# Sharing the one-hot construction of the edge count between VectorE and ScalarE

A Trainium2 kernel in raw Bass, reviewed for correctness before it was run.

## The reference

~~~python
import numpy as np
import jax
import jax.numpy as jnp
def _softmax(x, axis=-1):
    return jax.nn.softmax(x, axis=axis)
def _gelu(x):
    return jax.nn.gelu(x, approximate=True)
def _silu(x):
    return jax.nn.silu(x)
def _sigmoid(x):
    return jax.nn.sigmoid(x)
def _layernorm(x, axis=-1, eps=1e-05):
    m = jnp.mean(x, axis=axis, keepdims=True)
    v = jnp.var(x, axis=axis, keepdims=True)
    return (x - m) / jnp.sqrt(v + eps)
def _scatter_add(tgt, idx, src, axis=0):
    return tgt.at[idx].add(src)
def _segment_sum(src, seg, n):
    return jax.ops.segment_sum(src, seg, n)
kernel_name = 'mk_gnn_preln_d4_gnn_r8_7be420'
def setup_inputs(seed: int=0):
    np.random.seed(seed)
    _w = jnp.asarray
    def _rec_inputs():
        import jax
        import jax.numpy as jnp
        _gk = jax.random.key(seed)
        x = -0.000202 + 1 * jax.random.normal(jax.random.fold_in(_gk, 1), (12500, 64), jnp.float32)
        src = jax.random.randint(jax.random.fold_in(_gk, 2), (200000,), 0, 12500, jnp.int32)
        dst = jnp.minimum((12500 * jax.random.uniform(jax.random.fold_in(_gk, 3), (200000,)) ** 2.0).astype(jnp.int32), 99999)
        _o = jnp.argsort(dst, stable=True)
        src = src[_o]
        dst = dst[_o]
        return (x, src, dst)
    x, src, dst = _rec_inputs()
    def _L0_gnn_setup():
        import jax, jax.numpy as jnp
        import numpy as np
        N = 12500
        D = 64
        H = 128
        E = 200000
        key = jax.random.key(seed)
        k_nodes, k_edges, k_w1, k_w2 = jax.random.split(key, 4)
        nodes = jax.random.normal(k_nodes, (N, D), dtype=jnp.float32)
        edges = jax.random.randint(k_edges, (E, 2), 0, N, dtype=jnp.int32)
        W1 = jax.random.normal(k_w1, (2 * D, H), dtype=jnp.float32) * (1.0 / np.sqrt(2 * D))
        b1 = jnp.zeros((H,), dtype=jnp.float32)
        W2 = jax.random.normal(k_w2, (H, D), dtype=jnp.float32) * (1.0 / np.sqrt(H))
        b2 = jnp.zeros((D,), dtype=jnp.float32)
        return {'nodes': nodes, 'edges': edges, 'W1': W1, 'b1': b1, 'W2': W2, 'b2': b2}
    _L0_gnn_all = _L0_gnn_setup()
    _L0_gnn_in = {k: v for k, v in _L0_gnn_all.items() if k in ('W1', 'b1', 'W2', 'b2')}
    del _L0_gnn_all
    def _L1_gnn_setup():
        import jax, jax.numpy as jnp
        import numpy as np
        N_NODES = 12500
        N_EDGES = 125000
        D = 64
        def _graph_conv(h, src, dst, n, W_root, W_rel, b):
            agg = jax.ops.segment_sum(h[src], dst, num_segments=n)
            return h @ W_root.T + agg @ W_rel.T + b
        key = jax.random.key(seed)
        ks = jax.random.split(key, 8)
        s = 1.0 / np.sqrt(D)
        x = jax.random.normal(ks[0], (N_NODES, D), dtype=jnp.float32)
        edge_index = jax.random.randint(ks[1], (2, N_EDGES), 0, N_NODES, dtype=jnp.int64)
        W1_root = jax.random.uniform(ks[2], (D, D), jnp.float32, -s, s)
        W1_rel = jax.random.uniform(ks[3], (D, D), jnp.float32, -s, s)
        b1 = jax.random.uniform(ks[4], (D,), jnp.float32, -s, s)
        W2_root = jax.random.uniform(ks[5], (D, D), jnp.float32, -s, s)
        W2_rel = jax.random.uniform(ks[6], (D, D), jnp.float32, -s, s)
        b2 = jax.random.uniform(ks[7], (D,), jnp.float32, -s, s)
        return {'x': x, 'edge_index': edge_index, 'dropout': 0, 'W1_root': W1_root, 'W1_rel': W1_rel, 'b1': b1, 'W2_root': W2_root, 'W2_rel': W2_rel, 'b2': b2}
    _L1_gnn_all = _L1_gnn_setup()
    _L1_gnn_in = {k: v for k, v in _L1_gnn_all.items() if k in ('W1_root', 'W1_rel', 'b1', 'W2_root', 'W2_rel', 'b2')}
    del _L1_gnn_all
    def _L2_gnn_setup():
        import jax, jax.numpy as jnp
        import numpy as np
        N_NODES = 6250
        N_EDGES = 100000
        D_IN = 64
        D_OUT = 64
        ALPHA = 0.5
        def _dir_norm_spmm(x, row, col, n):
            ones = jnp.ones(row.shape[0], dtype=x.dtype)
            out_deg = jax.ops.segment_sum(ones, row, num_segments=n)
            in_deg = jax.ops.segment_sum(ones, col, num_segments=n)
            dinv_out = jnp.where(out_deg > 0, jax.lax.rsqrt(jnp.maximum(out_deg, 1.0)), 0.0)
            dinv_in = jnp.where(in_deg > 0, jax.lax.rsqrt(jnp.maximum(in_deg, 1.0)), 0.0)
            w = dinv_out[row] * dinv_in[col]
            msgs = w[:, None] * x[col]
            return jax.ops.segment_sum(msgs, row, num_segments=n)
        key = jax.random.key(seed)
        k1, k2, k3, k4, k5, k6 = jax.random.split(key, 6)
        x = jax.random.normal(k1, (N_NODES, D_IN), dtype=jnp.float32)
        edge_index = jax.random.randint(k2, (2, N_EDGES), 0, N_NODES, dtype=jnp.int64)
        s = 1.0 / np.sqrt(D_IN)
        W_src = jax.random.uniform(k3, (D_IN, D_OUT), dtype=jnp.float32, minval=-s, maxval=s)
        b_src = jax.random.uniform(k4, (D_OUT,), dtype=jnp.float32, minval=-s, maxval=s)
        W_dst = jax.random.uniform(k5, (D_IN, D_OUT), dtype=jnp.float32, minval=-s, maxval=s)
        b_dst = jax.random.uniform(k6, (D_OUT,), dtype=jnp.float32, minval=-s, maxval=s)
        return {'x': x, 'edge_index': edge_index, 'W_src': W_src, 'b_src': b_src, 'W_dst': W_dst, 'b_dst': b_dst}
    _L2_gnn_all = _L2_gnn_setup()
    _L2_gnn_in = {k: v for k, v in _L2_gnn_all.items() if k in ('W_src', 'b_src', 'W_dst', 'b_dst')}
    del _L2_gnn_all
    def _L3_gnn_setup():
        import jax, jax.numpy as jnp
        import numpy as np
        N_NODES = 12500
        N_EDGES = 200000
        IN_DIM = 64
        OUT_DIM = 64
        T_STEPS = 4
        W_SCALE = 0.01
        key = jax.random.key(seed)
        k0, k1, k2, k3, k4, k5 = jax.random.split(key, 6)
        Xv = jax.random.normal(k0, (N_NODES, IN_DIM), dtype=jnp.float32)
        edge_index = jax.random.randint(k1, (2, N_EDGES), 0, N_NODES, dtype=jnp.int64)
        W1 = jax.random.normal(k2, (OUT_DIM, IN_DIM), dtype=jnp.float32) * W_SCALE
        W2 = jax.random.normal(k3, (OUT_DIM, OUT_DIM), dtype=jnp.float32) * W_SCALE
        W3 = jax.random.normal(k4, (OUT_DIM, OUT_DIM), dtype=jnp.float32) * W_SCALE
        W4 = jax.random.normal(k5, (OUT_DIM, 1), dtype=jnp.float32) * W_SCALE
        return {'Xv': Xv, 'edge_index': edge_index, 'W1': W1, 'W2': W2, 'W3': W3, 'W4': W4}
    _L3_gnn_all = _L3_gnn_setup()
    _L3_gnn_in = {k: v for k, v in _L3_gnn_all.items() if k in ('W1', 'W2', 'W3', 'W4')}
    del _L3_gnn_all
    return {'x': x, 'src': src, 'dst': dst, 'L0_gnn_W1': _L0_gnn_in['W1'], 'L0_gnn_b1': _L0_gnn_in['b1'], 'L0_gnn_W2': _L0_gnn_in['W2'], 'L0_gnn_b2': _L0_gnn_in['b2'], 'L1_gnn_W1_root': _L1_gnn_in['W1_root'], 'L1_gnn_W1_rel': _L1_gnn_in['W1_rel'], 'L1_gnn_b1': _L1_gnn_in['b1'], 'L1_gnn_W2_root': _L1_gnn_in['W2_root'], 'L1_gnn_W2_rel': _L1_gnn_in['W2_rel'], 'L1_gnn_b2': _L1_gnn_in['b2'], 'L2_gnn_W_src': _L2_gnn_in['W_src'], 'L2_gnn_b_src': _L2_gnn_in['b_src'], 'L2_gnn_W_dst': _L2_gnn_in['W_dst'], 'L2_gnn_b_dst': _L2_gnn_in['b_dst'], 'L3_gnn_W1': _L3_gnn_in['W1'], 'L3_gnn_W2': _L3_gnn_in['W2'], 'L3_gnn_W3': _L3_gnn_in['W3'], 'L3_gnn_W4': _L3_gnn_in['W4']}
def reference(x, src, dst, L0_gnn_W1, L0_gnn_b1, L0_gnn_W2, L0_gnn_b2, L1_gnn_W1_root, L1_gnn_W1_rel, L1_gnn_b1, L1_gnn_W2_root, L1_gnn_W2_rel, L1_gnn_b2, L2_gnn_W_src, L2_gnn_b_src, L2_gnn_W_dst, L2_gnn_b_dst, L3_gnn_W1, L3_gnn_W2, L3_gnn_W3, L3_gnn_W4):
    import jax
    import jax.numpy as jnp
    def _L0_gnn_ref(nodes, edges, W1, b1, W2, b2):
        import jax, jax.numpy as jnp
        import numpy as np
        N = 12500
        D = 64
        H = 128
        E = 200000
        i = edges[:, 0]
        j = edges[:, 1]
        h_i = nodes[i]
        h_j = nodes[j]
        def mlp(x):
            return jax.nn.relu(x @ W1 + b1) @ W2 + b2
        m_ij = mlp(jnp.concatenate([h_i, h_j], axis=-1))
        m_ji = mlp(jnp.concatenate([h_j, h_i], axis=-1))
        out = nodes + jax.ops.segment_sum(m_ij, i, num_segments=N) + jax.ops.segment_sum(m_ji, j, num_segments=N)
        return out
    def _L1_gnn_ref(x, edge_index, dropout, W1_root, W1_rel, b1, W2_root, W2_rel, b2):
        import jax, jax.numpy as jnp
        import numpy as np
        N_NODES = 12500
        N_EDGES = 125000
        D = 64
        def _graph_conv(h, src, dst, n, W_root, W_rel, b):
            agg = jax.ops.segment_sum(h[src], dst, num_segments=n)
            return h @ W_root.T + agg @ W_rel.T + b
        n = x.shape[0]
        src, dst = (edge_index[0], edge_index[1])
        h = jax.nn.relu(_graph_conv(x, src, dst, n, W1_root, W1_rel, b1))
        out = jax.nn.relu(_graph_conv(h, src, dst, n, W2_root, W2_rel, b2))
        return out
    def _L2_gnn_ref(x, edge_index, W_src, b_src, W_dst, b_dst):
        import jax, jax.numpy as jnp
        import numpy as np
        N_NODES = 6250
        N_EDGES = 100000
        D_IN = 64
        D_OUT = 64
        ALPHA = 0.5
        def _dir_norm_spmm(x, row, col, n):
            ones = jnp.ones(row.shape[0], dtype=x.dtype)
            out_deg = jax.ops.segment_sum(ones, row, num_segments=n)
            in_deg = jax.ops.segment_sum(ones, col, num_segments=n)
            dinv_out = jnp.where(out_deg > 0, jax.lax.rsqrt(jnp.maximum(out_deg, 1.0)), 0.0)
            dinv_in = jnp.where(in_deg > 0, jax.lax.rsqrt(jnp.maximum(in_deg, 1.0)), 0.0)
            w = dinv_out[row] * dinv_in[col]
            msgs = w[:, None] * x[col]
            return jax.ops.segment_sum(msgs, row, num_segments=n)
        row, col = (edge_index[0], edge_index[1])
        n = x.shape[0]
        adj_norm_x = _dir_norm_spmm(x, row, col, n)
        adj_t_norm_x = _dir_norm_spmm(x, col, row, n)
        out = ALPHA * (adj_norm_x @ W_src + b_src) + (1.0 - ALPHA) * (adj_t_norm_x @ W_dst + b_dst)
        return out
    def _L3_gnn_ref(Xv, edge_index, W1, W2, W3, W4):
        import jax, jax.numpy as jnp
        import numpy as np
        N_NODES = 12500
        N_EDGES = 200000
        IN_DIM = 64
        OUT_DIM = 64
        T_STEPS = 4
        W_SCALE = 0.01
        n = Xv.shape[0]
        row = edge_index[0]
        col = edge_index[1]
        deg = jax.ops.segment_sum(jnp.ones(row.shape, Xv.dtype), row, num_segments=n)
        w4 = W4[:, 0]
        v3 = deg[:, None] * jax.nn.relu(w4)[None, :] @ W3.T
        base = Xv @ W1.T + v3
        emb = jnp.zeros((n, W1.shape[0]), Xv.dtype)
        for _ in range(T_STEPS):
            neigh = jax.ops.segment_sum(emb[col], row, num_segments=n)
            emb = jax.nn.relu(base + neigh @ W2.T)
        return emb
    edge_index = jnp.stack([src, dst])
    edge_index_t = jnp.stack([src, dst], axis=1)
    h = jnp.maximum(_layernorm(x, axis=-1), 0.0)
    x = x + _L0_gnn_ref(h, edge_index_t, L0_gnn_W1, L0_gnn_b1, L0_gnn_W2, L0_gnn_b2)
    h = jnp.maximum(_layernorm(x, axis=-1), 0.0)
    x = x + _L1_gnn_ref(h, edge_index, 0, L1_gnn_W1_root, L1_gnn_W1_rel, L1_gnn_b1, L1_gnn_W2_root, L1_gnn_W2_rel, L1_gnn_b2)
    h = jnp.maximum(_layernorm(x, axis=-1), 0.0)
    x = x + _L2_gnn_ref(h, edge_index, L2_gnn_W_src, L2_gnn_b_src, L2_gnn_W_dst, L2_gnn_b_dst)
    h = jnp.maximum(_layernorm(x, axis=-1), 0.0)
    x = x + _L3_gnn_ref(h, edge_index, L3_gnn_W1, L3_gnn_W2, L3_gnn_W3, L3_gnn_W4)
    return x
_drawn_inputs = setup_inputs
def setup_inputs(seed=0):
    import zlib
    import numpy as np
    out = dict(_drawn_inputs(seed))
    spreads = {'L0_gnn_b1': (0.0, 0.1), 'L0_gnn_b2': (0.0, 0.1)}
    factors = {'L1_gnn_b1': 4.966,
     'L1_gnn_b2': 30.759,
     'L2_gnn_W_src': 8.0,
     'L2_gnn_b_src': 64.0,
     'L2_gnn_W_dst': 8.0,
     'L2_gnn_b_dst': 64.0,
     'L3_gnn_W1': 8.0,
     'L3_gnn_W2': 8.0,
     'L3_gnn_W3': 8.0,
     'L3_gnn_W4': 8.0}
    for name, (base, spread) in spreads.items():
        noise = np.random.default_rng([zlib.crc32(name.encode()), seed]).standard_normal(out[name].shape)
        drawn = base * np.exp(spread * noise) if base else spread * noise
        out[name] = jnp.asarray(drawn.astype(out[name].dtype))
    for name, factor in factors.items():
        out[name] = (out[name] * factor).astype(out[name].dtype)
    return out
~~~

## The kernel before

This version passed the check below.

Parts that the change does not touch are left out, as marked.

~~~python
import concourse.bass as bass
from concourse import mybir
from contextlib import ExitStack
F32 = mybir.dt.float32
BF16 = mybir.dt.bfloat16
I32 = mybir.dt.int32
ALU = mybir.AluOpType
ACT = mybir.ActivationFunctionType
AX = mybir.AxisListType
P = 128
N = 12500
D = 64
H = 128
E = 200000
GROUP = 17
BUFS = 4
AHEAD = BUFS - 1
EDGE_COLS = 1564
ROUNDS = EDGE_COLS // (BUFS * GROUP)
EDGES = P * EDGE_COLS
LAST_EDGES = E - (P - 1) * EDGE_COLS
NODE_COLS = (N + P - 1) // P
NODES = P * NODE_COLS
LAST_NODES = N - (NODE_COLS - 1) * P
NO_NODE = P * P - 1
CHUNK = 7
CHUNK_PAIRS = NODE_COLS // (2 * CHUNK)
DIGIT_BITS = 7
TILES = EDGES // P
BLOCKS = (TILES + P - 1) // P
LAST_TILES = TILES - (BLOCKS - 1) * P
LOW_AT, HIGH_AT, TURN_AT = 3, 8, 12
EPS = 1e-5
assert EDGE_COLS == BUFS * GROUP * ROUNDS and EDGES >= E and 0 < LAST_EDGES <= EDGE_COLS
assert NODE_COLS == 2 * CHUNK * CHUNK_PAIRS
class Link:
    def __init__(self, eng, sem):
        self.eng, self.sem, self.before, self.n = eng, sem, 0, 0
    def __call__(self, ins):
        self.n += 1
        ins.then_inc(self.sem, 1)
        self.eng.wait_ge(self.sem, self.before + self.n)
    def start_loop(self):
        self.done, self.n = self.before + self.n, 0
    def iteration(self, i, steps):
        self.before, self.n = self.done + i * steps, 0
    def end_loop(self, rounds, steps):
        assert self.n == steps, (self.n, steps)
        self.before, self.n = self.done + rounds * steps, 0
class Scope:
    def __init__(self, nc, ctx, prefix):
        self.nc, self.ctx, self.prefix, self.sems = nc, ctx, prefix, []
    def sb(self, name, shape, dtype):
        return self.ctx.enter_context(self.nc.sbuf_tensor(self.prefix + name, shape, dtype))
    def ps(self, name, shape, dtype):
        return self.ctx.enter_context(self.nc.psum_tensor(self.prefix + name, shape, dtype))
    def sem(self, name):
        if not self.sems:
            self.ctx.callback(self.clear)
        self.sems.append(self.nc.alloc_semaphore(self.prefix + name))
        return self.sems[-1]
    def clear(self):
        self.nc.clear_and_free_semaphores(self.sems)
        self.nc.all_engine_barrier()
def part_wait(eng):
    eng.nop(nofuse=True)
def wait_if(eng, sem, value):
    if not (isinstance(value, int) and value <= 0):
        eng.wait_ge(sem, value)
def run_rounds(eng, rounds, body):
    body(0)
    with eng.Fori(1, rounds - 1) as i:
        body(i)
    body(rounds - 1)
def rows(ap):
    return bass.IndirectOffsetOnAxis(ap=ap, axis=0)
class Constants:
    def __init__(self, s):
        self.row = s.sb("row", [P, P], F32)
        self.row_b = s.sb("row_b", [P, P], BF16)
        self.part = s.sb("part", [P, 1], F32)
        self.part_start = s.sb("part_start", [P, 1], F32)
# ... lines 83 to 86 left out
        self.after = s.sb("after", [P, P], F32)
        self.ones = s.sb("ones", [P, P], F32)
        self.eps = s.sb("eps", [P, 1], F32)
class Nodes:
# ... lines 91 to 96 left out
class EdgeColumns:
    def __init__(self, s, other_low, other_high):
        self.key_col = s.sb("key_col", [P, TILES], F32)
        self.payload = s.sb("payload", [P, TILES, 2], I32)
        self.low = [s.sb("low", [P, TILES], BF16), other_low]
        self.high = [s.sb("high", [P, TILES], BF16), other_high]
class Order:
    def __init__(self, s, side):
# ... lines 105 to 122 left out
def constants(nc, cst):
    with ExitStack() as ctx:
# ... lines 125 to 136 left out
        def _(dve):
            link = Link(dve, link_sem)
            dve.wait_ge(iota_done, 3)
            nc.vector.tensor_copy(cst.row[:, :], row_i[:, :])
            nc.vector.tensor_copy(cst.row_b[:, :], row_i[:, :])
            nc.vector.tensor_copy(cst.part_start[:, :], pos_i[:, :])
            link(nc.vector.tensor_copy(cst.part[:, :], part_i[:, :]))
# ... lines 144 to 148 left out
            nc.vector.memset(cst.eps[:, :], EPS)
            link(nc.vector.memset(cst.ones[:, :], 1.0))
def load_edges(nc, cst, name, raw, keys, others, key_rows):
    with ExitStack() as ctx:
        s = Scope(nc, ctx, name)
        tiles_i = [s.sb(f"tiles_i{k}", [P, BLOCKS, P], I32) for k in range(2)]
        tiles_f = [s.sb(f"tiles_f{k}", [P, BLOCKS, P], F32) for k in range(2)]
        col_i = s.sb("col_i", [P, TILES], I32)
        digit_i = s.sb("digit_i", [P, TILES], I32)
        table_row = s.sb("table_row", [P, TILES], F32)
        turned = s.ps("turned", [P, BLOCKS, P], F32)
        padded, loaded, converted = s.sem("padded"), s.sem("loaded"), s.sem("converted")
# ... lines 161 to 173 left out
        @block.scalar
        def _(act):
            load(act, 1, others)
        @block.gpsimd
        def _(pool):
            for k in range(2):
                pool.memset(tiles_i[k][:, BLOCKS - 1, :], NO_NODE).then_inc(padded, 1)
        @block.sync
        def _(sp):
            load(sp, 0, keys)
            sp.wait_ge(converted, 2)
            sp.dma_start(key_rows[0:(BLOCKS - 1) * P * P].rearrange("(b g p) -> g b p", b=BLOCKS - 1, p=P),
                         tiles_f[0][:, 0:BLOCKS - 1, :]).then_inc(rows_stored, 16)
            sp.dma_start(key_rows[(BLOCKS - 1) * P * P:EDGES].rearrange("(g p) -> g p", p=P),
                         tiles_f[0][0:LAST_TILES, BLOCKS - 1, :]).then_inc(rows_stored, 16)
            sp.wait_ge(rows_stored, 32)
        @block.tensor
        def _(pe):
            for k in range(2):
                pe.wait_ge(converted, 2)
                if k == 1:
                    pe.wait_ge(read_done, 1)
                for b in range(BLOCKS):
                    g = P if b < BLOCKS - 1 else LAST_TILES
                    last = nc.tensor.transpose(turned[:, b, 0:g], tiles_f[k][0:g, b, :], cst.ident[0:g, 0:g])
                last.then_inc(turned_done, 1)
        @block.vector
        def _(dve):
            link = Link(dve, link_sem)
            dve.wait_ge(loaded, 96)
            for k in range(2):
                nc.vector.tensor_copy(tiles_f[k][:, :, :], tiles_i[k][:, :, :]).then_inc(converted, 1)
            flat = turned[:, :, :].rearrange("p b g -> p (b g)")[:, 0:TILES]
            for k in range(2):
                dve.wait_ge(turned_done, k + 1)
                if k == 0:
                    nc.vector.tensor_copy(raw.key_col[:, :], flat)
                nc.vector.tensor_copy(col_i[:, :], flat).then_inc(read_done, 1)
                dve.wait_ge(read_done, k + 1)
                if k == 0:
                    nc.vector.tensor_copy(raw.payload[:, :, 0], col_i[:, :])
                for digit, op, by in ((raw.low[k], ALU.bitwise_and, P - 1),
                                      (raw.high[k], ALU.logical_shift_right, DIGIT_BITS)):
                    link(nc.vector.tensor_scalar(digit_i[:, :], col_i[:, :], by, None, op))
                    link(nc.vector.tensor_copy(digit[:, :], digit_i[:, :]))
            link(nc.vector.scalar_tensor_tensor(out=table_row[:, :], in0=raw.low[1][:, :], scalar=float(NODE_COLS),
                                                in1=raw.high[1][:, :], op0=ALU.mult, op1=ALU.add))
            link(nc.vector.tensor_scalar(raw.payload[:, :, 1], table_row[:, :], float(NODES - 1), None, ALU.min))
def one_hot(nc, cst, out, digit, width):
    shape = [P, GROUP, width]
    return nc.vector.tensor_tensor(out, cst.row_b[:, 0:width].unsqueeze(1).to_broadcast(shape),
                             digit.unsqueeze(2).to_broadcast(shape), ALU.is_equal)
def count_edges(nc, cst, low, high, o):
    with ExitStack() as ctx:
        s = Scope(nc, ctx, "cnt_")
        one_low = s.sb("one_low", [P, 2, GROUP, P], BF16)
        one_high = s.sb("one_high", [P, 2, GROUP, NODE_COLS], BF16)
        zero_b = s.sb("zero_b", [P, P], BF16)
        counted = s.ps("counted", [P, NODE_COLS], F32)
        hot_ready, hot_free, zeroed, sums_done = s.sem("hot_ready"), s.sem("hot_free"), s.sem("zeroed"), s.sem("sums")
        block = ctx.enter_context(nc.Block())
        rounds = TILES // (2 * GROUP)
        @block.vector
        def _(dve):
            nc.vector.memset(zero_b[:, :], 0.0).then_inc(zeroed, 1)
            def round_(i):
                for b in range(2):
                    wait_if(dve, hot_free, i * 2 + b - 1)
                    at = bass.ds((i * 2 + b) * GROUP, GROUP)
                    one_hot(nc, cst, one_low[:, b, :, :], low[:, at], P)
                    one_hot(nc, cst, one_high[:, b, :, :], high[:, at], NODE_COLS).then_inc(hot_ready, 1)
            run_rounds(dve, rounds, round_)
            dve.wait_ge(sums_done, 1)
            nc.vector.tensor_copy(o.count[:, :], counted[:, :])
        @block.tensor
        def _(pe):
            pe.wait_ge(zeroed, 1)
            nc.tensor.matmul(counted[:, :], zero_b[:, :], zero_b[:, 0:NODE_COLS], start=True, stop=False)
            def round_(i):
                for b in range(2):
                    pe.wait_ge(hot_ready, i * 2 + b + 1)
                    for u in range(GROUP):
                        last = nc.tensor.matmul(counted[:, :], one_low[:, b, u, :], one_high[:, b, u, :],
                                                start=False, stop=False)
                    last.then_inc(hot_free, 1)
            run_rounds(pe, rounds, round_)
            nc.tensor.matmul(counted[:, :], zero_b[:, :], zero_b[:, 0:NODE_COLS], start=False, stop=True).then_inc(sums_done, 1)
def place_nodes(nc, cst, name, o):
    with ExitStack() as ctx:
        s = Scope(nc, ctx, name)
        total = s.sb("total", [P, NODE_COLS], F32)
        col_end = s.sb("col_end", [P, NODE_COLS], F32)
        has = s.sb("has", [P, NODE_COLS], F32)
        work = s.sb("work", [P, NODE_COLS], F32)
        root = s.sb("root", [P, NODE_COLS], F32)
        within = s.ps("within", [P, NODE_COLS], F32)
        totals = s.ps("totals", [P, NODE_COLS], F32)
        degree_ready, root_done, prefix_done, link_sem = s.sem("degree"), s.sem("root"), s.sem("prefix"), s.sem("link")
        block = ctx.enter_context(nc.Block())
        @block.tensor
        def _(pe):
            nc.tensor.matmul(within[:, :], cst.up_to[:, :], o.count[:, :], start=True, stop=True)
            nc.tensor.matmul(totals[:, :], cst.ones[:, :], o.count[:, :], start=True, stop=True).then_inc(prefix_done, 1)
        @block.scalar
        def _(act):
            act.wait_ge(degree_ready, 1)
            nc.scalar.activation(root[:, :], o.inv_root[:, :], ACT.Sqrt).then_inc(root_done, 1)
        @block.vector
        def _(dve):
            link = Link(dve, link_sem)
            nc.vector.tensor_scalar(o.inv_root[:, :], o.count[:, :], 1.0, None, ALU.max).then_inc(degree_ready, 1)
            link(nc.vector.tensor_scalar(has[:, :], o.count[:, :], 0.0, None, ALU.is_gt))
            dve.wait_ge(prefix_done, 1)
            link(nc.vector.tensor_copy(total[:, :], totals[:, :]))
            link(nc.vector.tensor_tensor_scan(out=col_end[:, :], data0=cst.ones[:, 0:NODE_COLS], data1=total[:, :],
                                              initial=0.0, op0=ALU.mult, op1=ALU.add))
            link(nc.vector.tensor_tensor(col_end[:, :], col_end[:, :], total[:, :], ALU.subtract))
            link(nc.vector.tensor_tensor(work[:, :], col_end[:, :], within[:, :], ALU.add))
            link(nc.vector.tensor_tensor(o.start[:, :], work[:, :], o.count[:, :], ALU.subtract))
            link(nc.vector.tensor_scalar(work[:, :], work[:, :], -1.0 - EDGES, None, ALU.add))
            link(nc.vector.tensor_tensor(work[:, :], work[:, :], has[:, :], ALU.mult))
            link(nc.vector.tensor_scalar(o.end_row[:, :], work[:, :], float(EDGES), None, ALU.add))
            link(nc.vector.tensor_scalar(work[:, :], o.start[:, :], -float(EDGES), None, ALU.add))
            link(nc.vector.tensor_tensor(work[:, :], work[:, :], has[:, :], ALU.mult))
            link(nc.vector.tensor_scalar(o.start_row[:, :], work[:, :], float(EDGES), None, ALU.add))
            dve.wait_ge(root_done, 1)
            link(nc.vector.reciprocal(o.inv_root[:, :], root[:, :]))
            link(nc.vector.tensor_tensor(o.inv_root[:, :], o.inv_root[:, :], has[:, :], ALU.mult))
def sort_edges(nc, cst, name, raw, nodes, key_rows, sorted_edges, fills=(), states=()):
    with ExitStack() as ctx:
        s = Scope(nc, ctx, name)
        keys = s.sb("keys", [P, 2, GROUP, P], F32)
        one_low = s.sb("one_low", [P, 2, GROUP, P], BF16)
        one_high = s.sb("one_high", [P, 2, GROUP, NODE_COLS], BF16)
        low_t = s.sb("low_t", [P, 2, GROUP, P], F32)
        place = s.sb("place", [P, 2, NODE_COLS], F32)
# ... lines 310 to 314 left out
        payload = s.sb("payload", [P, 2, GROUP, 2], I32)
        pad_place = s.sb("pad_place", [P, TILES], F32)
        place_i = s.sb("place_i", [P, TILES], I32)
        zeros = s.sb("zeros", [P, GROUP * H], F32)
        table = s.ps("table", [P, 512], F32)[:, 0:NODE_COLS]
        read = s.ps("read", [P, 2, 512], F32)
        turned = s.ps("turned", [P, 24, P], BF16)
        iota_done, keys_in = s.sem("iota_done"), [s.sem("keys_in0"), s.sem("keys_in1")]
        keys_free, hot_ready, hot_free = s.sem("keys_free"), s.sem("hot_ready"), s.sem("hot_free")
        turned_done, low_t_ready, table_ready = s.sem("turned"), s.sem("low_t_ready"), s.sem("table")
        read_done, read_free, table_counted = s.sem("read"), s.sem("read_free"), s.sem("table_counted")
        target_ready, link_sem = s.sem("target"), s.sem("link")
        scattered = [s.sem("scattered0"), s.sem("scattered1")]
        zeroed, filled = s.sem("zeroed"), s.sem("filled")
        rounds = TILES // (2 * GROUP)
        block = ctx.enter_context(nc.Block())
        @block.sync
        def _(sp):
            flat = key_rows.rearrange("(a e) -> a e", a=1)
            sp.wait_ge(zeroed, 1)
            def round_(i):
                for b in range(2):
                    wait_if(sp, keys_free, i * 2 + b - 1)
                    piece = flat[:, bass.ds((i * 2 + b) * (GROUP * P), GROUP * P)]
                    sp.dma_start(keys[:, b, :, :].rearrange("p g e -> p (g e)"),
                                 piece.to_broadcast([P, GROUP * P])).then_inc(keys_in[b], 16)
                    for fill in fills:
                        view = fill[0:EDGES, :].rearrange("(p t) f -> p (t f)", p=P)
                        sp.dma_start(view[:, bass.ds((i * 2 + b) * (GROUP * H), GROUP * H)],
                                     zeros[:, :]).then_inc(filled, 16)
            run_rounds(sp, rounds, round_)
            for state, width in states:
                sp.dma_start(state[EDGES:EDGES + P, :], zeros[:, 0:width]).then_inc(filled, 16)
            wait_if(sp, filled, 16 * (len(fills) * rounds * 2 + len(states)))
        @block.gpsimd
        def _(pool):
            pool.memset(zeros[:, :], 0.0).then_inc(zeroed, 1)
            pool.iota(place_i[:, :], pattern=[[P, TILES]], base=0, channel_multiplier=0).then_inc(iota_done, 1)
            def round_(i):
                for b in range(2):
                    pool.wait_ge(target_ready, i * 2 + b + 1)
                    part_wait(pool)
                    for u in range(GROUP):
                        pool.indirect_dma_start(out=sorted_edges[:, :], out_offset=rows(target[:, b, u:u + 1]),
                                                in_=payload[:, b, u, :], in_offset=None).then_inc(scattered[b], 16)
            run_rounds(pool, rounds, round_)
            for b in range(2):
                pool.wait_ge(scattered[b], 16 * GROUP * rounds)
        @block.vector
        def _(dve):
# ... lines 365 to 369 left out
            def hot_low(group, b):
                one_hot(nc, cst, one_low[:, b, :, :], raw.low[0][:, bass.ds(group * GROUP, GROUP)], P)
            def hot_high(group, b):
                one_hot(nc, cst, one_high[:, b, :, :], raw.high[0][:, bass.ds(group * GROUP, GROUP)],
                        NODE_COLS).then_inc(hot_ready, 1)
            hot_low(0, 0)
            hot_high(0, 0)
            dve.wait_ge(hot_ready, 1)
            link.start_loop()
            steps = 2
            def round_(i):
                link.iteration(i, steps)
                for b in range(2):
                    group = i * 2 + b
                    at = bass.ds(group * GROUP, GROUP)
                    next_group = not (isinstance(i, int) and i == rounds - 1 and b == 1)
                    dve.wait_ge(keys_in[b], 16 * (i + 1))
                    for u in range(GROUP):
# ... lines 388 to 390 left out
                        compared = nc.vector.scalar_tensor_tensor(
                            out=same[:, v, :], in0=keys[:, b, u, :], scalar=raw.key_col[:, bass.ds(t, 1)],
                            in1=cst.after[:, :], op0=ALU.is_equal, op1=ALU.mult, accum_out=rank[:, b, u:u + 1])
                        if u == GROUP - 1:
                            compared.then_inc(keys_free, 1)
                        dve.wait_ge(read_done, t + 1)
                        nc.vector.scalar_tensor_tensor(
                            out=picked[:, v, :], in0=one_high[:, b, u, :], scalar=1.0,
                            in1=read[:, v, 0:NODE_COLS], op0=ALU.mult, op1=ALU.mult,
                            accum_out=base[:, b, u:u + 1]).then_inc(read_free, 1)
                        if next_group and u == LOW_AT:
                            wait_if(dve, hot_free, group)
                            hot_low(group + 1, 1 - b)
                        if next_group and u == HIGH_AT:
# ... lines 405 to 407 left out
                    wait_if(dve, scattered[b], i * (16 * GROUP))
                    part_wait(dve)
                    nc.vector.tensor_copy(payload[:, b, :, :], raw.payload[:, at, :])
                    nc.vector.tensor_tensor(target[:, b, :], rank[:, b, :], base[:, b, :], ALU.add).then_inc(target_ready, 1)
                    dve.wait_ge(target_ready, group + 1)
            run_rounds(dve, rounds, round_)
        @block.scalar
        def _(act):
            nc.scalar.copy(place[:, 0, :], nodes.start[:, :]).then_inc(table_ready, 1)
            act.wait_ge(turned_done, 1)
            nc.scalar.copy(low_t[:, 0, :, :], turned[:, 0:GROUP, :]).then_inc(low_t_ready, 1)
            def round_(i):
                for b in range(2):
                    group = i * 2 + b
                    for u in range(GROUP):
                        v = b * GROUP + u
                        act.wait_ge(table_counted, group * GROUP + u + 1)
                        nc.scalar.copy(place[:, (v + 1) % 2, :], table).then_inc(table_ready, 1)
                        if u == TURN_AT and not (isinstance(i, int) and i == rounds - 1 and b == 1):
                            act.wait_ge(turned_done, group + 2)
                            nc.scalar.copy(low_t[:, 1 - b, :, :], turned[:, 0:GROUP, :]).then_inc(low_t_ready, 1)
            run_rounds(act, rounds, round_)
        @block.tensor
        def _(pe):
# ... lines 432 to 435 left out
            nc.tensor.matmul(table, cst.ident[:, :], nodes.start[:, :], start=True, stop=True)
            pe.wait_ge(hot_ready, 1)
            turn(0)
            def round_(i):
                for b in range(2):
                    group = i * 2 + b
                    pe.wait_ge(low_t_ready, group + 1)
                    for u in range(GROUP):
# ... lines 444 to 454 left out
                        if u == TURN_AT and not (isinstance(i, int) and i == rounds - 1 and b == 1):
                            pe.wait_ge(hot_ready, group + 2)
                            turn(1 - b)
            run_rounds(pe, rounds, round_)
def edge_order(nc, cst, name, order, keys=None, others=None, sorted_edges=None, unsorted=None):
    from_sort = sorted_edges is not None
    with ExitStack() as ctx:
# ... lines 462 to 537 left out
        def _(pe):
            pe.wait_ge(firsts_ready, 1)
            nc.tensor.matmul(first_rows, first_of[:, :], cst.ident[:, :], start=True, stop=True).then_inc(firsts_turned, 1)
            if unsorted is not None:
                pe.wait_ge(drops_ready, 1)
                nc.tensor.matmul(all_drops, cst.ones[:, :], drops[:, 0:1], start=True, stop=True).then_inc(drops_summed, 1)
def prepare_weights(nc, cst, w, args):
    (W1, b1, W2, b2, W1_root, W1_rel, g_b1, W2_root, W2_rel, g_b2, W_src, b_src, W_dst, b_dst,
# ... lines 546 to 596 left out
def normalise(nc, link, act_part, out, x, t):
    wide = [P, CHUNK, D]
    part_wait(link.eng)
    link(nc.vector.reduce_sum(t.mean[:, :], x, AX.X))
    link(nc.vector.tensor_scalar(t.mean[:, :], t.mean[:, :], 1.0 / D, None, ALU.mult))
    link(nc.vector.tensor_tensor(t.centred[:, :, :], x, t.mean[:, :].unsqueeze(2).to_broadcast(wide), ALU.subtract))
    link(nc.vector.tensor_tensor(t.squares[:, :, :], t.centred[:, :, :], t.centred[:, :, :], ALU.mult))
    part_wait(link.eng)
    act_part(nc.vector.reduce_sum(t.var[:, :], t.squares[:, :, :], AX.X))
    link(nc.vector.reciprocal(t.std[:, :], t.std[:, :]))
# ... lines 607 to 618 left out
def fill_starts(nc, cst, order, nodes, target_table, fill):
    with ExitStack() as ctx:
# ... lines 621 to 631 left out
        def _(dve):
            def round_(j):
                for b in range(2):
                    wait_if(dve, scattered[b], j * (16 * CHUNK))
                    part_wait(dve)
                    nc.vector.tensor_copy(starts[:, b, :], nodes.start_row[:, bass.ds((j * 2 + b) * CHUNK, CHUNK)]).then_inc(starts_ready, 1)
            run_rounds(dve, CHUNK_PAIRS, round_)
        @block.gpsimd
# ... lines 640 to 651 left out
def first_layer_tables(nc, cst, w, order, nodes, x, x_sb, source_table, target_table, fill):
    with ExitStack() as ctx:
# ... lines 654 to 669 left out
        def _(pool):
            pool.memset(x_sb[:, last_col, :], 0.0).then_inc(padded, 1)
            def round_(j):
                for b in range(2):
                    pool.wait_ge(ends_ready, j * 2 + b + 1)
                    part_wait(pool)
                    for c in range(CHUNK):
                        pool.indirect_dma_start(out=fill[:, :], out_offset=rows(starts[:, b, c:c + 1]),
# ... lines 678 to 696 left out
        @block.scalar
        def _(act):
            def root(chunk):
                act.wait_ge(var_ready, chunk + 1)
                nc.scalar.activation(t.std[:, :], t.var[:, :], ACT.Sqrt, bias=cst.eps[:, 0:1], scale=1.0 / D).then_inc(std_ready, 1)
            root(0)
            def round_(j):
                for b in range(2):
                    act.wait_ge(turned_done, j * 2 + b + 1)
                    nc.scalar.copy(h_t[:, :, :], turned[:, 0:CHUNK, :]).then_inc(h_t_ready, 1)
                    if not (isinstance(j, int) and j == CHUNK_PAIRS - 1 and b == 1):
# ... lines 708 to 710 left out
        def _(pe):
            def round_(j):
                for b in range(2):
                    pe.wait_ge(h_ready, j * 2 + b + 1)
                    part_wait(pe)
                    for c in range(CHUNK):
                        last = nc.tensor.transpose(turned[:, c, :], h[:, b, c, :], cst.ident[:, :])
# ... lines 718 to 725 left out
        def _(dve):
# ... lines 727 to 738 left out
            def round_(j):
                link.iteration(j, 2 * 6)
                for b in range(2):
# ... lines 742 to 746 left out
                    wait_if(dve, scattered, j * (16 * 2 * CHUNK))
                    part_wait(dve)
                    nc.vector.tensor_copy(ends[:, b, :, 0:H], products[:, 0:CHUNK, 0:H])
                    nc.vector.tensor_copy(starts[:, b, :], nodes.start_row[:, bass.ds(chunk * CHUNK, CHUNK)])
# ... lines 751 to 754 left out
def sum_mlp_over_edges(nc, cst, name, order, table, state, fill, count=None):
    with ExitStack() as ctx:
# ... lines 757 to 780 left out
        def _(sp):
            def load_ends(group, b):
                sp.dma_start(ends[:, b % 2, :, :].rearrange("p u f -> p (u f)"),
                             fill_v[:, bass.ds(group * (GROUP * H), GROUP * H)]).then_inc(ends_in[b % 2], 16)
            load_ends(0, 0)
            sp.wait_ge(cleared, 2)
# ... lines 787 to 804 left out
        @block.scalar
        def _(act):
            def stage(group, b):
                nc.scalar.copy(idx[:, b % BUFS, :], order.gather_rows[:, bass.ds(group * GROUP, GROUP)]).then_inc(idx_ready, 1)
            def relu(group, b):
                act.wait_ge(added, group + 1)
                nc.scalar.activation(got[:, b % BUFS, :, :], got[:, b % BUFS, :, :], ACT.Relu).then_inc(rows_ready, 1)
            for group in range(AHEAD):
                stage(group, group)
            relu(0, 0)
            def round_(i):
                for b in range(BUFS):
                    group = i * BUFS + b
                    if not past_end(i, b, AHEAD):
                        act.wait_ge(scanned, group * GROUP + 1)
                        stage(group + AHEAD, b + AHEAD)
                    if not past_end(i, b, 1):
# ... lines 822 to 824 left out
        def _(dve):
# ... lines 826 to 851 left out
            def round_(i):
                for b in range(BUFS):
                    group = i * BUFS + b
                    more = not past_end(i, b, 1)
                    if count is not None:
                        wait_if(dve, hot_free, group - 1)
                        at = bass.ds(group * GROUP, GROUP)
                        one_hot(nc, cst, one_low[:, b % 2, :, :], low[:, at], P)
                        one_hot(nc, cst, one_high[:, b % 2, :, :], high[:, at], NODE_COLS).then_inc(hot_ready, 1)
                    if more:
                        dve.wait_ge(ends_in[(b + 1) % 2], (i * 2 + (b + 1) // 2 + 1) * 16)
# ... lines 863 to 876 left out
        def _(pe):
            if count is not None:
                pe.wait_ge(hot_ready, 1)
                nc.tensor.matmul(counted, zero_b[:, :], zero_b[:, 0:NODE_COLS], start=True, stop=False)
                def round_(i):
                    for b in range(BUFS):
                        pe.wait_ge(hot_ready, i * BUFS + b + 1)
                        for u in range(GROUP):
                            last = nc.tensor.matmul(counted, one_low[:, b % 2, u, :], one_high[:, b % 2, u, :],
                                                    start=False, stop=False)
                        last.then_inc(hot_free, 1)
                run_rounds(pe, ROUNDS, round_)
                nc.tensor.matmul(counted, zero_b[:, :], zero_b[:, 0:NODE_COLS], start=False, stop=True).then_inc(sums_done, 1)
# ... lines 890 to 892 left out
def gather_groups(pool, table, got, idx, idx_ready, stored, gathered):
    def round_(i):
        for b in range(BUFS):
            pool.wait_ge(idx_ready, i * BUFS + b + 1)
            wait_if(pool, stored[b], i * 16)
            part_wait(pool)
            for u in range(GROUP):
                pool.indirect_dma_start(out=got[:, b, u, :], out_offset=None, in_=table[:, :],
# ... lines 901 to 909 left out
def sum_over_edges(nc, cst, name, order, table, state):
    with ExitStack() as ctx:
# ... lines 912 to 937 left out
        @block.scalar
        def _(act):
            def stage(group, b):
                nc.scalar.copy(idx[:, b % BUFS, :], order.gather_rows[:, bass.ds(group * GROUP, GROUP)]).then_inc(idx_ready, 1)
            for group in range(AHEAD):
                stage(group, group)
            def round_(i):
                for b in range(BUFS):
                    group = i * BUFS + b
                    if not (isinstance(i, int) and i == ROUNDS - 1 and b + AHEAD >= BUFS):
                        act.wait_ge(scanned, group * GROUP + 1)
                        stage(group + AHEAD, b + AHEAD)
            run_rounds(act, ROUNDS, round_)
# ... lines 951 to 972 left out
def update_nodes(nc, cst, name, kind, sums, weights, nodes_of, w, x_sb, h_sb, tables, out=None):
    width = 2 * D if kind == "edge" else D
    with ExitStack() as ctx:
# ... lines 976 to 1004 left out
        def _(pool):
            def round_(j):
                for b in range(2):
                    pool.wait_ge(idx_ready, j * 2 + b + 1)
                    part_wait(pool)
                    for c in range(CHUNK):
                        for k, (order, state) in enumerate(sums):
# ... lines 1012 to 1031 left out
        @block.scalar
        def _(act):
            def make_pair(j, b):
                chunk = j * 2 + b
                at = bass.ds(chunk * CHUNK, CHUNK)
                if kind == "edge":
                    return
                act.wait_ge(summed[b], (j + 1) * (16 * CHUNK * of_sums))
                wait_if(act, turned_done, chunk)
                if kind == "directed":
                    for c in range(CHUNK):
# ... lines 1043 to 1049 left out
            def take_turned_h(chunk):
                act.wait_ge(h_turned_done, chunk + 1)
                nc.scalar.copy(h_t[:, :, :], h_turned[:, 0:CHUNK, :]).then_inc(h_t_ready, 1)
            make_pair(0, 0)
            def round_(j):
                for b in range(2):
                    chunk = j * 2 + b
                    act.wait_ge(turned_done, chunk + 1)
                    nc.scalar.copy(pair_t[:, :, :], turned[:, 0:CHUNK, :]).then_inc(pair_t_ready, 1)
                    if not (isinstance(j, int) and j == rounds - 1 and b == 1):
# ... lines 1060 to 1062 left out
                    if normal:
                        act.wait_ge(var_ready, chunk + 1)
                        nc.scalar.activation(t.std[:, :], t.var[:, :], ACT.Sqrt, bias=cst.eps[:, 0:1], scale=1.0 / D).then_inc(std_ready, 1)
            run_rounds(act, rounds, round_)
            if kind == "directed":
                take_turned_h(2 * rounds - 1)
        @block.tensor
        def _(pe):
            def step_product_of(chunk, b):
                pe.wait_ge(h_ready, chunk + 1)
                part_wait(pe)
                for c in range(CHUNK):
                    last = nc.tensor.transpose(h_turned[:, c, :], new_h[:, b, c, :], cst.ident[:, :])
# ... lines 1076 to 1100 left out
        def _(dve):
            link = Link(dve, link_sem)
            def stage_rows(b, at):
                part_wait(dve)
                for k, (order, state) in enumerate(sums):
                    last = nc.vector.tensor_copy(idx[:, b, k, :], nodes_of[order].end_row[:, at])
# ... lines 1107 to 1111 left out
            def chunk_steps(j, b, more):
# ... lines 1113 to 1131 left out
                dve.wait_ge(product_done, chunk + 1)
                nc.vector.tensor_tensor(y[:, :, :], product[:, 0:CHUNK, :], bias, ALU.add).then_inc(product_taken, 1)
                dve.wait_ge(product_taken, chunk + 1)
                if tables and kind != "directed":
                    wait_if(dve, stored, j * (16 * 2 * len(tables)))
                if kind in ("conv1", "step"):
# ... lines 1138 to 1140 left out
                    if kind == "conv1":
                        part_wait(dve)
                        link(nc.vector.tensor_copy(h_sb[:, at, :], to_table[:, b, 0, :, :]))
                    return
# ... lines 1145 to 1157 left out
                if kind == "edge":
                    part_wait(dve)
                    nc.vector.tensor_copy(to_table[:, b, 0, :, :], h_sb[:, at, :]).then_inc(table_ready, 1)
                elif kind == "conv2":
# ... lines 1162 to 1165 left out
                elif kind == "directed":
                    part_wait(dve)
                    nc.vector.tensor_copy(h_sb[:, at, :], new_h[:, b, :, :]).then_inc(h_ready, 1)
                    if not (isinstance(j, int) and chunk == 0):
                        first_step(chunk - 1, 1 - b, j + b - 1)
            def first_step(chunk, b, j):
                at = bass.ds(chunk * CHUNK, CHUNK)
                wait_if(dve, table_ready, chunk)
                part_wait(dve)
                nc.vector.tensor_tensor(step_y[:, :, :], w.degree_row[:, :].unsqueeze(1).to_broadcast(wide),
                                        nodes_of[0].count[:, at].unsqueeze(2).to_broadcast(wide),
# ... lines 1177 to 1181 left out
                wait_if(dve, stored, j * (16 * 2))
                part_wait(dve)
                nc.vector.tensor_scalar(to_table[:, b, 0, :, :], step_y[:, :, :], 0.0, None, ALU.max).then_inc(table_ready, 1)
            steps = {"edge": 2 * 8, "conv1": 2, "conv2": 2 * 8, "directed": 2 * 7, "step": 2, "last": 4}[kind]
# ... lines 1186 to 1194 left out
def graph_layers(nc, x, src, dst, *weights_and_out):
    weights, out = weights_and_out[:-1], weights_and_out[-1]
    def dram(name, shape, dtype=F32):
        return nc.dram_tensor(name, shape, dtype, kind="Internal").ap()
# ... lines 1199 to 1253 left out
_INS = ['x', 'src', 'dst', 'L0_gnn_W1', 'L0_gnn_b1', 'L0_gnn_W2', 'L0_gnn_b2', 'L1_gnn_W1_root', 'L1_gnn_W1_rel',
        'L1_gnn_b1', 'L1_gnn_W2_root', 'L1_gnn_W2_rel', 'L1_gnn_b2', 'L2_gnn_W_src', 'L2_gnn_b_src', 'L2_gnn_W_dst',
        'L2_gnn_b_dst', 'L3_gnn_W1', 'L3_gnn_W2', 'L3_gnn_W3', 'L3_gnn_W4']
def kernel(**inputs):
# ... lines 1258 to 1263 left out
    for name in _INS:
        a = _np.ascontiguousarray(inputs[name])
        arrays[f"in_{name}_dram"] = a
        args.append(nc.dram_tensor(f"in_{name}_dram", a.shape, _mybir.dt.from_np(a.dtype), kind="ExternalInput").ap())
    out = nc.dram_tensor("out_0_dram", (N, D), F32, kind="ExternalOutput").ap()
# ... lines 1269 to 1272 left out
~~~

## The change

The count of edges per node multiplies one-hot matrices of the low and high digits of each key, and building those matrices on VectorE alone limits the phase. The change leaves the first 12 of every 17 edge columns with VectorE and gives the last `ACT_COLS = 5` to ScalarE. ScalarE computes the squared distance of the digit from an iota row and then `Relu(1 - square)`, which is one where the digit matches and zero elsewhere. TensorE waits for both producers before it multiplies a group.

~~~diff
--- before.py
+++ after.py
@@ -28,8 +28,9 @@
 DIGIT_BITS = 7
 TILES = EDGES // P
 BLOCKS = (TILES + P - 1) // P
 LAST_TILES = TILES - (BLOCKS - 1) * P
+ACT_COLS = 5
 LOW_AT, HIGH_AT, TURN_AT = 3, 8, 12
 EPS = 1e-5
 assert EDGE_COLS == BUFS * GROUP * ROUNDS and EDGES >= E and 0 < LAST_EDGES <= EDGE_COLS
 assert NODE_COLS == 2 * CHUNK * CHUNK_PAIRS
@@ -218,41 +219,69 @@
                     link(nc.vector.tensor_copy(digit[:, :], digit_i[:, :]))
             link(nc.vector.scalar_tensor_tensor(out=table_row[:, :], in0=raw.low[1][:, :], scalar=float(NODE_COLS),
                                                 in1=raw.high[1][:, :], op0=ALU.mult, op1=ALU.add))
             link(nc.vector.tensor_scalar(raw.payload[:, :, 1], table_row[:, :], float(NODES - 1), None, ALU.min))
-def one_hot(nc, cst, out, digit, width):
-    shape = [P, GROUP, width]
+def one_hot(nc, cst, out, digit, width, columns=GROUP):
+    shape = [P, columns, width]
     return nc.vector.tensor_tensor(out, cst.row_b[:, 0:width].unsqueeze(1).to_broadcast(shape),
                              digit.unsqueeze(2).to_broadcast(shape), ALU.is_equal)
 def count_edges(nc, cst, low, high, o):
     with ExitStack() as ctx:
         s = Scope(nc, ctx, "cnt_")
         one_low = s.sb("one_low", [P, 2, GROUP, P], BF16)
         one_high = s.sb("one_high", [P, 2, GROUP, NODE_COLS], BF16)
         zero_b = s.sb("zero_b", [P, P], BF16)
+        low_f, high_f = s.sb("low_f", [P, TILES], F32), s.sb("high_f", [P, TILES], F32)
+        off = s.sb("off", [P, ACT_COLS, P + NODE_COLS], BF16)
         counted = s.ps("counted", [P, NODE_COLS], F32)
         hot_ready, hot_free, zeroed, sums_done = s.sem("hot_ready"), s.sem("hot_free"), s.sem("zeroed"), s.sem("sums")
+        floats_ready, off_ready, act_hot_ready = s.sem("floats"), s.sem("off"), s.sem("act_hot")
         block = ctx.enter_context(nc.Block())
         rounds = TILES // (2 * GROUP)
+        dve_cols = GROUP - ACT_COLS
         @block.vector
         def _(dve):
             nc.vector.memset(zero_b[:, :], 0.0).then_inc(zeroed, 1)
+            nc.vector.tensor_copy(low_f[:, :], low[:, :])
+            nc.vector.tensor_copy(high_f[:, :], high[:, :]).then_inc(floats_ready, 1)
             def round_(i):
                 for b in range(2):
                     wait_if(dve, hot_free, i * 2 + b - 1)
-                    at = bass.ds((i * 2 + b) * GROUP, GROUP)
-                    one_hot(nc, cst, one_low[:, b, :, :], low[:, at], P)
-                    one_hot(nc, cst, one_high[:, b, :, :], high[:, at], NODE_COLS).then_inc(hot_ready, 1)
+                    at = bass.ds((i * 2 + b) * GROUP, dve_cols)
+                    one_hot(nc, cst, one_low[:, b, 0:dve_cols, :], low[:, at], P, dve_cols)
+                    one_hot(nc, cst, one_high[:, b, 0:dve_cols, :], high[:, at], NODE_COLS, dve_cols).then_inc(hot_ready, 1)
             run_rounds(dve, rounds, round_)
             dve.wait_ge(sums_done, 1)
             nc.vector.tensor_copy(o.count[:, :], counted[:, :])
+        @block.scalar
+        def _(act):
+            act.wait_ge(floats_ready, 1)
+            def round_(i):
+                for b in range(2):
+                    group = i * 2 + b
+                    wait_if(act, act_hot_ready, group)
+                    part_wait(act)
+                    for u in range(ACT_COLS):
+                        at = bass.ds(group * GROUP + dve_cols + u, 1)
+                        nc.scalar.activation(off[:, u, 0:P], cst.row_b[:, :], ACT.Square, bias=low_f[:, at], scale=-1.0)
+                        last = nc.scalar.activation(off[:, u, P:P + NODE_COLS], cst.row_b[:, 0:NODE_COLS], ACT.Square,
+                                                    bias=high_f[:, at], scale=-1.0)
+                    last.then_inc(off_ready, 1)
+                    act.wait_ge(off_ready, group + 1)
+                    wait_if(act, hot_free, group - 1)
+                    part_wait(act)
+                    nc.scalar.activation(one_low[:, b, dve_cols:GROUP, :], off[:, :, 0:P], ACT.Relu, bias=cst.ones[:, 0:1], scale=-1.0)
+                    nc.scalar.activation(one_high[:, b, dve_cols:GROUP, :], off[:, :, P:P + NODE_COLS], ACT.Relu,
+                                         bias=cst.ones[:, 0:1], scale=-1.0).then_inc(act_hot_ready, 1)
+            run_rounds(act, rounds, round_)
         @block.tensor
         def _(pe):
             pe.wait_ge(zeroed, 1)
             nc.tensor.matmul(counted[:, :], zero_b[:, :], zero_b[:, 0:NODE_COLS], start=True, stop=False)
             def round_(i):
                 for b in range(2):
                     pe.wait_ge(hot_ready, i * 2 + b + 1)
+                    pe.wait_ge(act_hot_ready, i * 2 + b + 1)
                     for u in range(GROUP):
                         last = nc.tensor.matmul(counted[:, :], one_low[:, b, u, :], one_high[:, b, u, :],
                                                 start=False, stop=False)
                     last.then_inc(hot_free, 1)
~~~

## The check

The check is the build for the chip, then a run in the instruction-level simulator with its race detector on. The run must end, and the outputs must be finite and agree with the reference within bounds. The ways it can end:

A. it passes
B. a data race: two accesses to the same memory (SBUF, PSUM or DRAM) that nothing orders, a PSUM bank conflict among them
C. a semaphore race: a wait that different increments can meet, or an increment or clear that is not ordered with a wait and can change what the wait sees
D. deadlock or hang: instructions wait on each other for ever, whether the build finds the cycle, the simulator stops, or the run times out
E. NaN or inf turns up in an output or on the way
F. wrong values: finite, but they differ from the reference by more than the check allows
G. a read of memory that was never written or still holds another tile's data, or an access out of bounds
H. the build refuses the kernel: no space, an operand or instruction that the hardware rules do not allow, or a check of the builder such as low-precision accumulation
I. the chip stops the program with an error

## The review, before the run

The sizes are `TILES` = 1564, `GROUP` = 17, 46 rounds of two groups, `NODE_COLS` = 98 and `dve_cols` = 12.

**`one_low` / `one_high`.** VectorE writes columns 0:12 and ScalarE writes 12:17, so the writers are disjoint and together cover all 17. TensorE reads after `pe.wait_ge(hot_ready, i * 2 + b + 1)` and `pe.wait_ge(act_hot_ready, i * 2 + b + 1)`. Each semaphore rises once per group, on the second of its engine's two instructions. The old code already relied on in-order completion in this way for `hot_ready`.

For reuse, group g overwrites the slot of group g-2. Both producers wait for `hot_free` >= g-1, which means groups 0 to g-2 are multiplied. Groups 0 and 1 give -1 and 0, which `wait_if` skips. Group 2 waits for 1 and group 91 waits for 90.

**`off`.** This buffer is single, written and read by ScalarE only.
- Read after write: the tenth Square carries `off_ready`, and `act.wait_ge(off_ready, group + 1)` stands before the Relus.
- Write after read: `wait_if(act, act_hot_ready, group)` holds the next Squares until the previous group's second Relu is complete.
- Coverage: the Squares write columns 0:128 and 128:226 for all five `u`, so the Relus read nothing unwritten.

**`low_f` / `high_f`.** Two VectorE copies run in order and the second increments `floats_ready`. ScalarE waits for 1 before its loop. Nothing writes them again.

**Semaphores.** `off_ready` and `act_hot_ready` are raised only by ScalarE, `floats_ready` only by VectorE and `hot_free` only by TensorE. Every wait has one ordered source of increments. The final values are 92, 92, 1 and 92. The scope's callback clears them after the block has closed.

**Deadlock.** Group g on ScalarE needs TensorE to have finished g-2, and TensorE's group g needs both producers' g. VectorE does not wait for ScalarE. There is no cycle, and the first two groups start freely.

**PSUM.** `counted` is still written only by TensorE and read by VectorE after `sums_done`. The opening matmul with `start=True` and the zero seed are unchanged.

**Numerics.** Digits 0 to 127 are exact in bf16 and fp32. `Square(low - row)` is zero on a match and at least 1 otherwise. Rounding to bf16 (at most 16129) cannot bring a nonzero square below 1. `Relu(1 - s)` is therefore exactly 1 or 0. Padding keys have high digit 127 against columns 0 to 97, so their smallest square is 900 and they stay uncounted, as with `is_equal`.

**Shapes and space.** The Relu input `off[:, :, 0:P]` and output `one_low[:, b, dve_cols:GROUP, :]` are both [128, 5, 128]; the high pair is [128, 5, 98]. The last index is 91*17 + 12 + 4 = 1563, in range. The additions are about 12.5 KB of floats and 2.3 KB of `off` per partition. `sort_edges` allocates far more. The names `off` for both a tensor and a semaphore follow existing pairs such as `root` and `table`. `one_hot` keeps its default for other callers.

**Least trusted.** The operand `bias=low_f[:, at]` is a per-partition pointer with a loop-dependent offset on an activation. VectorE already takes `raw.key_col[:, bass.ds(t, 1)]` this way, but no visible ScalarE line does. Twenty such pointers per round also need address registers; the sort's VectorE loop builds 34 comparable offsets. Two loop-valued waits in a row before the matmul have a precedent in `make_pair`, with `summed[b]` then `turned_done`. The Square function has no visible earlier use here, though the Trainium skill's "ScalarE: Activation LUTs" page lists it among the activation functions.

Chances: A 0.88, B 0.02, C 0.02, D 0.01, E 0.005, F 0.015, G 0.01, H 0.035, I 0.005.

Forecast: A

## The result

The version passed the check.

## Which parts matter

Each of these was run through the same check:

- the change without its part at lines 242 to 244 (from `at = bass.ds((i * 2 + b) * GROUP, GROUP)`) of the kernel before: failed with a data race ("RaceCondition: Single-core race (core 0) / WRITE(cnt_one_low) without proper synchronization with prior op WRITE(cnt_one_low) which is DVE instruction #31, but this WRITE is only synchronized with DVE instructions through #30. / Prior Instruction I-217 : DVE TensorTensor out=[dt.bfloat16@cnt_one_low_set:[[4352, 128], [1, 2176]]] in=[dt.bfloat16@row_b_set:[[128, 128], [0, 17], [1, 128]], dt.bfloat16@raw_low_set:[[1564, 128], [1, 17], [0, 128]]] op=AluOpType.is_equal ")
- the change without its part at lines 248 to 255 (from `@block.tensor`) of the kernel before: read memory that it had not written, or went out of bounds ("RuntimeError: Attempt to read data for sbuf tensor cnt_one_low (id: 43) accessed memory that's potentially conflicting with /   - ld_tiles_i0 (line 55, ")

## Why

The change splits `one_low` and `one_high` between two producers and must keep three things: every column has exactly one writer, TensorE waits for both writers, and neither writer runs over a group still being multiplied.

**One writer per column.** VectorE fills `one_low[:, b, 0:dve_cols, :]`, columns 0 to 11. ScalarE fills `one_low[:, b, dve_cols:GROUP, :]`, columns 12 to 16. Two runs decide this.
- With the VectorE lines left as before, the check reported a data race between two writes of `cnt_one_low`. The earlier write is a VectorE `is_equal` over 2176 elements per partition, which is 17 × 128, the full group. The narrowed instruction would cover 12 × 128 = 1536. That the later write is ScalarE's `Relu` is inferred from the code, since the printed message does not name its engine. Both engines would have stored the same ones and zeros there, so comparing values could not expose this slip.
- With the ScalarE block and the `act_hot_ready` wait left out, columns 12 to 16 have no writer, while TensorE still loops `for u in range(GROUP)`. The simulator refused a read of `cnt_one_low` whose memory it called potentially conflicting with `ld_tiles_i0`, a buffer of the earlier loading phase.

**Both producers before the multiply.** TensorE waits with `pe.wait_ge(hot_ready, i * 2 + b + 1)` and `pe.wait_ge(act_hot_ready, i * 2 + b + 1)`. Each semaphore rises once per group, on the later of its engine's two one-hot instructions, so 46 rounds of two groups end at 92. Leaving out only the second wait should leave the read of columns 12 to 16 unordered (not run).

**Reuse of the two slots.** Group g reuses the slot of group g-2. `wait_if(act, hot_free, group - 1)` asks that groups 0 to g-2 be multiplied, and VectorE's wait has the same count. Asking for `group + 1` would hang: ScalarE's group 0 would need one multiplied group, which TensorE cannot give before `act_hot_ready` reaches 1 (not run).

**The single `off` buffer.** `act.wait_ge(off_ready, group + 1)` puts the Relus after the ten Squares. `wait_if(act, act_hot_ready, group)` puts the next Squares after the previous Relus. Each increment sits on the last instruction of its batch, so it relies on ScalarE finishing in order; the passing run accepts that. Neither wait was left out alone (not run).

**The float copies.** `floats_ready` rises on the second VectorE copy, and ScalarE waits for it before its loop. Nothing writes `low_f` or `high_f` afterwards.

**The numbers.** `scale=-1.0` with the digit as bias gives digit minus row. Its square is 0 on a match and at least 1 otherwise, and rounding to bf16 cannot take a nonzero square below 1. `Relu` with bias 1 and scale -1 then gives exactly 1 or 0. A padding key is 16383, so its high digit is 127; against columns 0 to 97 its smallest square is 900, and it is not counted.

**What stays open.** The second left-out part removed the ScalarE block and TensorE's wait together, so it shows that the columns need a writer and not that each wait is needed. Nothing shown measures whether the phase became faster.

## On a chip

A simulator pass does not show that the chip's tables give these exact squares, but the margin looks good: the Trainium skill's "ScalarE: Activation LUTs" page gives `Square` and `Relu` a 1 ULP table budget, and storing the square as bf16 absorbs an error that small around 1 if the store rounds to nearest. The timing of the split on a chip rests on nothing shown.

## The review in hindsight

The forecast was right. The deciding step was "the writers are disjoint and together cover all 17", followed by tying TensorE's read to one increment per group from each producer. The two partial runs break the two halves of that sentence: full-width VectorE writes race, and missing ScalarE writes leave bytes of an earlier buffer.

The least trusted place, `bias=low_f[:, at]` with a loop-dependent offset, built and ran. The review supported it by analogy with a VectorE operand.

One line is loose: "VectorE does not wait for ScalarE." It does so indirectly, because `hot_free` rises only after TensorE has waited for `act_hot_ready`. The conclusion stands, since for group g both producers need TensorE to have finished no group later than g-2, and ScalarE's other waits are met by its own earlier instructions and by VectorE's float copies, which wait for nothing in this block.

## What to carry to other kernels

When work on one buffer is divided between engines, check that the slices are disjoint, that together they cover everything the consumer reads, and that the consumer waits for every writer; the runs above failed on an overlap and on a gap. The overlapping unordered writes failed this check even though both writers would have stored the same values, so a comparison of values is no substitute for ordering. Narrow the old producer in the same change that adds the new one.
